# A change to a kernel

A Trainium2 kernel in Tile. Each change is traced through the code before it is run; then its result is given, and at the end why.

## The inputs

From the reference program:

~~~python
kernel_name = 'mk_conv_seq_d4_conv_nchw64_434d3b'
~~~

The reference program's inputs, by name, type and shape:

~~~text
x: float32 [2, 64, 96, 96]
L0_conv_g_w: float32 [64, 64]
L0_conv_g_b: float32 [64]
L0_conv_theta_w: float32 [64, 64]
L0_conv_theta_b: float32 [64]
L0_conv_phi_w: float32 [64, 64]
L0_conv_phi_b: float32 [64]
L0_conv_w_w: float32 [64, 64]
L0_conv_w_b: float32 [64]
L0_conv_bn_gamma: float32 [64]
L0_conv_bn_beta: float32 [64]
L0_conv_bn_mean: float32 [64]
L0_conv_bn_var: float32 [64]
L1_conv_dwh_w: float32 [64, 1, 3, 1]
L1_conv_dwh_b: float32 [64]
L1_conv_dww_w: float32 [64, 1, 1, 3]
L1_conv_dww_b: float32 [64]
L1_conv_conv_w: float32 [64, 64, 1, 1]
L1_conv_conv_b: float32 [64]
L1_conv_bn_g: float32 [64]
L1_conv_bn_b: float32 [64]
L1_conv_bn_m: float32 [64]
L1_conv_bn_v: float32 [64]
L1_conv_ln_g: float32 [64]
L1_conv_ln_b: float32 [64]
L1_conv_in_proj_w: float32 [256, 64]
L1_conv_convd_w: float32 [128, 1, 4]
L1_conv_convd_b: float32 [128]
L1_conv_x_proj_w: float32 [36, 128]
L1_conv_dt_proj_w: float32 [128, 4]
L1_conv_dt_proj_b: float32 [128]
L1_conv_A_log: float32 [128, 16]
L1_conv_Dp: float32 [128]
L1_conv_out_proj_w: float32 [64, 128]
L2_conv_norm_w: float32 [4, 64]
L2_conv_in_proj_w: float32 [4, 256, 64]
L2_conv_conv_w: float32 [4, 128, 1, 4]
L2_conv_conv_b: float32 [4, 128]
L2_conv_x_proj_w: float32 [4, 36, 128]
L2_conv_dt_proj_w: float32 [4, 128, 4]
L2_conv_dt_proj_b: float32 [4, 128]
L2_conv_A_log: float32 [4, 128, 16]
L2_conv_Dp: float32 [4, 128]
L2_conv_out_proj_w: float32 [4, 64, 128]
L2_conv_tlin_w: float32 [128, 64]
L2_conv_tlin_b: float32 [64]
L2_conv_flin_w: float32 [128, 64]
L2_conv_flin_b: float32 [64]
L3_conv_conv_w: float32 [72, 64]
~~~

## The kernel

This version passes the check below. Parts that the changes do not touch are left out, as marked.

~~~python
from contextlib import ExitStack
from types import SimpleNamespace
import numpy as np
import concourse.bass as bass
import concourse.tile as tile
from concourse import mybir
from concourse._compat import with_exitstack
from concourse.masks import make_identity
FP = mybir.dt.float32
AF = mybir.ActivationFunctionType
ALU = mybir.AluOpType
AX = mybir.AxisListType
PSUM = bass.MemoryType.PSUM
P = 128
B, C, H, W = 2, 64, 96, 96
L = H * W
EPS = 1e-5
NB = 512
D_STATE, DT_RANK, D_CONV = 16, 4, 4
HALF = 4 * W
CH = 2 * HALF
SEQS = CH // W
NMAMBA = 5
# ... lines 24 to 35 left out
def offsets(spec):
    at, n = {}, 0
    for name, width in spec:
        at[name] = (n, n + width)
# ... lines 40 to 43 left out
def rows_of(b):
    return slice(b * C, (b + 1) * C)
def setup(ctx, tc, x, cols, mats, dtw):
    nc = tc.nc
    const = ctx.enter_context(tc.tile_pool(name="const", bufs=1))
    big = ctx.enter_context(tc.tile_pool(name="big", bufs=1))
# ... lines 50 to 52 left out
    k.dtw = const.tile([DT_RANK, NMAMBA * P], FP, name="dtw")
# ... lines 54 to 56 left out
    k.xa = big.tile([P, L], FP, name="xa")
    k.xb = big.tile([P, L], FP, name="xb")
    step = L // 6
    for i in range(6):
        nc.sync.dma_start(out=k.xa[:, bass.ts(i, step)], in_=x[:, bass.ts(i, step)])
    k.ident = const.tile([P, P], FP, name="ident")
    make_identity(nc, k.ident)
    k.mean_c = const.tile([P, P], FP, name="mean_c")
# ... lines 65 to 67 left out
    k.eps = const.tile([P, 1], FP, name="eps")
# ... lines 69 to 71 left out
    k.col = lambda name, rows=slice(0, P): k.cols[rows, COL_AT[name][0] : COL_AT[name][1]]
    k.mat = lambda name, rows=slice(0, P): k.mats[rows, MAT_AT[name][0] : MAT_AT[name][1]]
    return k
def batch_norm(k, name, gamma, beta, mean, var, before):
    nc = k.nc
    sd = k.const.tile([P, 1], FP, name=f"{name}_sd")
    scale = k.const.tile([P, 1], FP, name=f"{name}_scale")
    bias = k.const.tile([P, 1], FP, name=f"{name}_bias")
    nc.scalar.activation(sd, k.col(var), AF.Sqrt, bias=k.eps)
    nc.vector.reciprocal(scale, sd)
    nc.vector.tensor_mul(scale, scale, k.col(gamma))
    nc.vector.tensor_sub(bias, k.col(before), k.col(mean))
    nc.vector.scalar_tensor_tensor(bias, bias, scale, k.col(beta), ALU.mult, ALU.add)
    return scale, bias
def layer0(k, x):
    nc, tc = k.nc, k.tc
    scale, bias = batch_norm(k, "bn0", "bn0_gamma", "bn0_beta", "bn0_mean", "bn0_var", "w_b")
    bad = layer0_direct(k, scale, bias)
    with tc.If(nc.values_load(bad, min_val=0, max_val=1) > 0):
        nc.sync.dma_start(out=k.xa, in_=x)
        layer0_general(k, scale, bias)
def layer0_direct(k, scale, bias):
    nc, tc = k.nc, k.tc
    KEYS = L // P
    FW = 3 * NB
    NBLK = L // NB
    low, high = 1e-26, 1e30
    with (
        tc.tile_pool(name="att", bufs=1) as att,
        tc.tile_pool(name="att_e", bufs=6) as ep,
        tc.tile_pool(name="att_w", bufs=2) as wp,
        tc.tile_pool(name="att_f", bufs=2, space=PSUM) as pf,
        tc.tile_pool(name="att_y", bufs=1, space=PSUM) as py,
        tc.tile_pool(name="att_m", bufs=1, space=PSUM) as pm,
    ):
# ... lines 107 to 112 left out
        for b in range(B):
# ... lines 114 to 117 left out
            for i in range(NBLK):
                blk = bass.ts(i, NB)
                p = pf.tile([P, FW], FP, tag="f", name="proj")
                x4 = k.xa[rows, blk].rearrange("p (m n) -> p m n", m=4)
                nc.tensor.matmul(p[:, :NB], lhsT=theta_w[rows].rearrange("p a c -> p (a c)"), rhs=k.xa[rows, blk], start=True, stop=True)
                for j in range(2):
                    nc.tensor.matmul(
                        p[rows_of(j), NB : NB + 2 * P].rearrange("p (m n) -> p m n", m=2),
                        lhsT=k.mat("phi_w", rows),
# ... lines 127 to 130 left out
                for j in range(4):
                    nc.tensor.matmul(
                        p[:, 2 * NB + j * C : 2 * NB + (j + 1) * C],
                        lhsT=k.xa[rows, bass.ts(4 * i + j, P)],
                        rhs=k.mat("g_w", rows),
# ... lines 136 to 138 left out
                nc.scalar.activation(theta[:, blk], p[:, :NB], AF.Identity, bias=k.col("theta_b"))
                nc.vector.tensor_scalar(phi[:, bass.ts(i, 2 * P)], p[:, NB : NB + 2 * P], k.col("phi_b"), None, ALU.add)
                nc.vector.tensor_add(
                    g[:, 4 * i : 4 * i + 4],
                    p[:, 2 * NB : 2 * NB + 4 * C].rearrange("p (j c) -> p j c", j=4),
                    k.mat("g_b").unsqueeze(1).to_broadcast([P, 4, C]),
                )
            def scores(i, pair):
                fs = [pf.tile([P, FW], FP, tag="f", name="f_exp") for _ in range(2)]
                for j in range(6):
                    m = 6 * pair + j
                    at = rows_of(m % 2)
                    nc.tensor.matmul(
                        fs[j // 3][:, bass.ts(j % 3, NB)],
                        lhsT=phi[at, bass.ts(m // 2, P)],
                        rhs=theta[at, bass.ts(i, NB)],
                        start=True,
                        stop=True,
                    )
                es = []
                for f in fs:
                    e = ep.tile([P, FW], FP, tag="e", name="e")
                    nc.scalar.activation(e, f, AF.Exp)
                    es.append(e)
                return es
            def values(y, pair, es):
                for j in range(6):
                    m = 6 * pair + j
                    nc.tensor.matmul(
                        y[rows_of(m % 2)],
                        lhsT=g[:, m, :],
                        rhs=es[j // 3][:, bass.ts(j % 3, NB)],
                        start=m < 2,
                        stop=m >= KEYS - 2,
                    )
            def project(i, acc, ys):
# ... lines 175 to 188 stand in the diff
            NPAIR = KEYS // 6
            steps = [(i, pair) for i in range(NBLK) for pair in range(NPAIR)]
            blocks = {}
            def finish(i, pair, es):
                if pair == 0:
# ... lines 194 to 200 stand in the diff
                if pair == 0:
                    blocks[i] = SimpleNamespace(acc=wp.tile([P, FW], FP, tag="acc", name="acc_e"))
                acc = blocks[i].acc
                es = scores(i, pair)
                if last is not None:
                    finish(*last)
                if pair == 0:
                    nc.vector.tensor_add(acc, es[0], es[1])
                else:
                    for e in es:
                        nc.vector.tensor_add(acc, acc, e)
                last = i, pair, es
                if pair == 1 and i:
                    project(i - 1, blocks[i - 1].acc, blocks[i - 1].ys)
            finish(*last)
            project(NBLK - 1, acc, blocks[NBLK - 1].ys)
        worst = att.tile([P, 1], FP, name="worst")
        nc.vector.tensor_reduce(worst, ok, AX.X, ALU.min)
        bad = k.const.tile([P, 1], mybir.dt.int32, name="bad")
        nc.vector.tensor_scalar(bad, worst, 0.5, None, ALU.is_lt)
        return bad[:1]
def layer0_general(k, scale, bias):
    nc, tc = k.nc, k.tc
    KR = 96
    KEYS = L // P
    FW = 3 * NB
    NBLK = L // NB
    with (
        tc.tile_pool(name="att", bufs=1) as att,
        tc.tile_pool(name="att_e", bufs=3) as ep,
        tc.tile_pool(name="att_w", bufs=2) as wp,
        tc.tile_pool(name="att_f", bufs=2, space=PSUM) as pf,
        tc.tile_pool(name="att_y", bufs=1, space=PSUM) as py,
        tc.tile_pool(name="att_m", bufs=1, space=PSUM) as pm,
    ):
# ... lines 236 to 238 left out
        for b in range(B):
            rows = rows_of(b)
            theta = att.tile([KR, L], FP, tag="theta", name=f"theta{b}")
            phi = att.tile([KR, L], FP, tag="phi", name=f"phi{b}")
            g = k.xb.rearrange("p (m c) -> p m c", m=KEYS)
# ... lines 244 to 247 left out
            for i in range(NBLK):
                blk = bass.ts(i, NB)
                p = pf.tile([P, FW], FP, tag="f", name="proj")
                nc.tensor.matmul(p[:C, :NB], lhsT=k.mat("theta_w", rows), rhs=k.xa[rows, blk], start=True, stop=True)
                nc.tensor.matmul(p[:C, NB : 2 * NB], lhsT=k.mat("phi_w", rows), rhs=k.xa[rows, blk], start=True, stop=True)
                for j in range(4):
                    nc.tensor.matmul(
                        p[:, 2 * NB + j * C : 2 * NB + (j + 1) * C],
                        lhsT=k.xa[rows, bass.ts(4 * i + j, P)],
# ... lines 257 to 267 left out
            def maxima(i):
                pt = pm.tile([P, NB], FP, tag="m", name="maxrow")
                for st in range(4):
                    mx = wp.tile([P, L // FW], FP, tag="mx", name="mx")
                    for mt in range(L // FW):
                        f = pf.tile([P, FW], FP, tag="f", name="f_max")
                        for j in range(3):
                            nc.tensor.matmul(
                                f[:, bass.ts(j, NB)],
                                lhsT=theta[:, bass.ts(4 * i + st, P)],
                                rhs=phi[:, bass.ts(3 * mt + j, NB)],
# ... lines 279 to 281 left out
                        nc.vector.reduce_max(mx[:, mt : mt + 1], f, axis=AX.X)
                    nc.vector.tensor_reduce(negmax[st][:, C : C + 1], mx, AX.X, ALU.max, negate=True)
                    nc.tensor.matmul(pt[: C + 1, bass.ts(st, P)], lhsT=negmax[st], rhs=k.ident, start=True, stop=True)
                nc.vector.tensor_copy(theta[C : C + 1, bass.ts(i, NB)], pt[C : C + 1])
            def attend(i):
                y = py.tile([P, NB], FP, tag="y", name="y_att")
                def values(mt, e):
                    for j in range(3):
                        m = 3 * mt + j
                        nc.tensor.matmul(y, lhsT=g[:, m, :], rhs=e[:, bass.ts(j, NB)], start=m == 0, stop=m == KEYS - 1)
                last = None
                for mt in range(KEYS // 3):
                    f = pf.tile([P, FW], FP, tag="f", name="f_exp")
                    for j in range(3):
                        nc.tensor.matmul(
                            f[:, bass.ts(j, NB)],
                            lhsT=phi[:, bass.ts(3 * mt + j, P)],
                            rhs=theta[:, bass.ts(i, NB)],
                            start=True,
                            stop=True,
                        )
                    e = ep.tile([P, FW], FP, tag="e", name="e")
                    nc.scalar.activation(e, f, AF.Exp)
                    if last is not None:
                        values(*last)
                    last = mt, e
                values(*last)
                inv = wp.tile([C, NB], FP, tag="inv", name="inv")
                nc.vector.reciprocal(inv, y[C:])
                yn = wp.tile([C, NB], FP, tag="yn", name="yn")
                nc.vector.tensor_mul(yn, y[:C], inv)
                return yn
            def project(i, yn):
                po = pm.tile([P, NB], FP, tag="m", name="po_att")
                nc.tensor.matmul(po[rows], lhsT=k.mat("w_w", slice(0, C)), rhs=yn, start=True, stop=True)
                t = wp.tile([P, NB], FP, tag="t", name="t_att")
                nc.scalar.activation(t[rows], po[rows], AF.Identity, bias=bias[rows], scale=scale[rows])
                out = k.xa[rows, bass.ts(i, NB)]
                nc.gpsimd.tensor_add(out, out, t[rows])
            maxima(0)
            yn = None
            for i in range(NBLK):
                if i + 1 < NBLK:
                    maxima(i + 1)
                if yn is not None:
# ... lines 327 to 339 stand in the diff
    t = SimpleNamespace()
    t.member = pool.tile([P, 8], FP, name="member")
    nc.vector.reduce_sum(t.member, k.ident.rearrange("p (g i) -> p i g", i=8), axis=AX.X)
    t.group = pool.tile([P, 2, G], FP, name="group")
    for j in range(2):
        nc.vector.reduce_sum(t.group[:, j], k.ident.rearrange("p (g i) -> p g i", i=8), axis=AX.X)
    t.turned = pool.tile([P, G, G], FP, name="turned")
# ... lines 347 to 410 stand in the diff
        self.k, self.nc, self.t = k, k.nc, tables
        self.wk, self.dram, self.ps_b, self.ps_x, self.ps_y, self.ps_m = wk, dram, ps_b, ps_x, ps_y, ps_m
    def work(self, tag, n=CH, **kw):
        return self.wk.tile([P, n], FP, tag=tag, name=tag, **kw)
    @staticmethod
# ... lines 416 to 479 stand in the diff
        nc.gpsimd.tensor_add(dt, dt, log)
        yield
        yield
        nc.gpsimd.tensor_mul(e, dt, u.xc)
        if not u.carry:
            first = W - 1 if u.rev else 0
            nc.gpsimd.memset(dt.rearrange("p (n t) -> p n t", t=W)[:, :, first : first + 1], 1e30)
        yield
        yield
        u.rows = self.dram.tile([2 * P, 2 * CH], FP, tag="rows", name="rows")
        for j in range(2):
            nc.sync.dma_start(out=u.rows[j * P : (j + 1) * P], in_=both)
    def read(self, u, step):
        u.dtu[step] = self.work("spread", 2 * CH, bufs=6)
        self.nc.sync.dma_start(out=u.dtu[step], in_=u.rows[8 * step : 8 * step + P])
    def decay(self, u, step):
        da = u.dtu[step][:, :CH]
        self.nc.scalar.activation(da, da, AF.Exp, scale=u.w.rates[:, step : step + 1])
    def shared(self, u):
        sides, u.B = self.two(self.ps_b, "b", "B")
        for j, p in enumerate(sides):
            self.nc.tensor.matmul(p, lhsT=u.w.bc[0], rhs=u.xc[:, bass.ts(j, HALF)], start=True, stop=True)
    def scan(self, u, step):
        nc = self.nc
        da, x = u.dtu[step][:, :CH], u.dtu[step][:, CH:]
        _, bx = self.two(self.ps_x, "x", "bx")
        nc.vector.tensor_mul(bx, x, u.B)
        h = u.h[step] = self.work("h", bufs=8)
        way = slice(None, None, -1) if u.rev else slice(None)
        first = u.carry[:, step : step + 1] if u.carry else 0.0
        nc.vector.tensor_tensor_scan(h[:, way], da[:, way], bx[:, way], first, ALU.mult, ALU.add)
        if u.carry:
            nc.gpsimd.tensor_copy(first, h[:, CH - 1 :])
        nc.gpsimd.tensor_mul(h, h, u.C)
# ... lines 514 to 576 stand in the diff
        tc.tile_pool(name="ssm_x", bufs=1, space=PSUM),
# ... lines 578 to 724 stand in the diff
    ):
        pad = wp.tile([P, HP, WP], FP, name="pad")
        nc.scalar.copy(pad[:, 1 : H + 1, 1 : W + 1], img)
        nc.gpsimd.tensor_copy(pad[:, 0:1, 1 : W + 1], img[:, 1:2, :])
        nc.gpsimd.tensor_copy(pad[:, HP - 1 :, 1 : W + 1], img[:, H - 2 : H - 1, :])
# ... lines 730 to 736 stand in the diff
        nc.tensor.matmul(pf, lhsT=gap, rhs=k.mat("filt_w"), start=True, stop=True)
        filt = wp.tile([P, TAPS, G], FP, name="filt")
        nc.scalar.activation(filt, pf.rearrange("p (g t) -> p t g", g=G), AF.Tanh)
        nc.vector.tensor_mul(filt, filt, k.mat("group").unsqueeze(1).to_broadcast([P, TAPS, G]))
        taps = wp.tile([P, TAPS], FP, name="taps")
        nc.vector.reduce_sum(taps, filt, axis=AX.X)
        n = H // 4
        for r in range(0, H, n):
            a = acc[:, r : r + n, :]
            for t in range(TAPS):
                i, j = divmod(t, 3)
                nc.vector.scalar_tensor_tensor(
                    a,
                    pad[:, r + i : r + i + n, j : j + W],
                    taps[:, t : t + 1],
                    img[:, r : r + n, :] if t == 0 else a,
# ... lines 753 to 765 stand in the diff
    return np.concatenate([v, v], axis=0)
MAMBA_ARGS = ("in_proj_w", "conv_w", "conv_b", "x_proj_w", "dt_proj_w", "dt_proj_b", "A_log", "Dp", "out_proj_w")
def laid_out(a):
    vec = {
        n: twice(a[f"L0_conv_{m}"])
        for n, m in (
            ("theta_b", "theta_b"),
            ("phi_b", "phi_b"),
            ("w_b", "w_b"),
            ("bn0_gamma", "bn_gamma"),
            ("bn0_beta", "bn_beta"),
            ("bn0_mean", "bn_mean"),
            ("bn0_var", "bn_var"),
        )
    }
    for n, m in (("bn1_g", "bn_g"), ("bn1_b", "bn_b"), ("bn1_m", "bn_m"), ("bn1_v", "bn_v")):
        vec[n] = twice(a[f"L1_conv_{m}"])
    for n in ("dwh_w", "dww_w", "dwh_b", "dww_b", "conv_b", "ln_g", "ln_b"):
        vec[n] = twice(a[f"L1_conv_{n}"])
    for n in ("tlin_b", "flin_b"):
        vec[n] = twice(a[f"L2_conv_{n}"])
    mat = {n: twice(a[f"L0_conv_{n}"].T) for n in ("theta_w", "phi_w", "g_w", "w_w")}
    mat["g_b"] = np.broadcast_to(a["L0_conv_g_b"], (P, C))
    mat["tlin_w"], mat["flin_w"] = a["L2_conv_tlin_w"], a["L2_conv_flin_w"]
    mat["conv_w"] = np.zeros((P, P), np.float32)
    for b in range(B):
        mat["conv_w"][rows_of(b), rows_of(b)] = a["L1_conv_conv_w"].reshape(C, C).T
    mat["filt_w"] = twice(a["L3_conv_conv_w"].T)
    mat["group"] = np.equal(np.arange(P)[:, None] % C // 8, np.arange(8)).astype(np.float32)
    dtw = []
    for i in range(NMAMBA):
        if i:
            p = {n: a[f"L2_conv_{n}"][i - 1] for n in MAMBA_ARGS}
            vec[f"norm_w{i}"] = twice(a["L2_conv_norm_w"][i - 1])
        else:
            p = {n: a[f"L1_conv_{'convd' + n[4:] if n.startswith('conv') else n}"] for n in MAMBA_ARGS}
        vec[f"convd_w{i}"] = p["conv_w"].reshape(P, D_CONV)
        for n, m in (("convd_b", "conv_b"), ("dt_b", "dt_proj_b"), ("Dp", "Dp")):
            vec[f"{n}{i}"] = p[m].reshape(P, 1)
        vec[f"A_log{i}"] = p["A_log"]
        mat[f"in_w{i}"] = twice(p["in_proj_w"].T)
        mat[f"x_w{i}"] = p["x_proj_w"].T
        mat[f"out_w{i}"] = p["out_proj_w"].T
        dtw.append(p["dt_proj_w"].T)
    return {
        "x": np.ascontiguousarray(a["x"].reshape(P, L)),
        "cols": np.concatenate([vec[n] for n, _ in COLS], axis=1),
        "mats": np.concatenate([mat[n] for n, _ in MATS], axis=1),
        "dtw": np.concatenate(dtw, axis=1),
    }
def kernel(**inputs):
    import concourse.bacc as bacc
    from concourse.bass_utils import run_bass_kernel_spmd
    arrays = laid_out({n: np.asarray(v) for n, v in inputs.items()})
# ... lines 820 to 829 left out
~~~

## The check

Each version is built for the chip and then run in the instruction-level simulator with its race detector on. The run must end, and the outputs must be finite and agree with the reference within bounds. A version can fail by a data race, a semaphore race, a deadlock, NaN or inf, wrong values, a read of memory that it has not written, or a refusal by the build. The simulator fills memory that was never written with NaN and refuses most reads of bytes that still belong to an earlier tile. Tile gives a tile its slot at its first write; tiles of one tag take their slots in the order in which the code first writes them, while other ready work may be reordered; a deadlock over slots is found when the kernel is built.

## Change 1, to the kernel above

~~~diff
--- before.py
+++ after.py
@@ -175,14 +175,14 @@
                 po = pm.tile([P, NB], FP, tag="m", name="sums")
                 for j in range(3):
                     nc.tensor.matmul(po, lhsT=ones, rhs=acc[:, bass.ts(j, NB)], start=j == 0, stop=j == 2)
-                inv = wp.tile([P, NB], FP, tag="inv", name="inv")
+                inv = wp.tile([P, NB], FP, tag="inv", bufs=1, name="inv")
                 nc.vector.scalar_tensor_tensor(ok, po, high, ok, ALU.is_le, ALU.mult)
                 nc.vector.scalar_tensor_tensor(ok, po, low, ok, ALU.is_ge, ALU.mult)
                 nc.vector.reciprocal(inv, po)
                 nc.vector.tensor_mul(inv, inv, ys)
                 po = pm.tile([P, NB], FP, tag="m", name="po_att")
                 nc.tensor.matmul(po[rows], lhsT=k.mat("w_w"), rhs=inv, start=True, stop=True)
-                t = wp.tile([P, NB], FP, tag="t", name="t_att")
+                t = wp.tile([P, NB], FP, tag="t", bufs=1, name="t_att")
                 nc.scalar.activation(t[rows], po[rows], AF.Identity, bias=bias[rows], scale=scale[rows])
                 out = k.xa[rows, bass.ts(i, NB)]
                 nc.gpsimd.tensor_add(out, out, t[rows])
@@ -194,7 +194,7 @@
                     blocks[i].y = py.tile([P, NB], FP, tag="y", name="y_att")
                 values(blocks[i].y, pair, es)
                 if pair == NPAIR - 1:
-                    blocks[i].ys = wp.tile([P, NB], FP, tag="ys", name="ys")
+                    blocks[i].ys = wp.tile([P, NB], FP, tag="ys", bufs=1, name="ys")
                     nc.vector.tensor_copy(blocks[i].ys, blocks[i].y)
             last = None
             for i, pair in steps:
@@ -327,13 +327,18 @@
                     project(i - 1, yn)
                 yn = attend(i)
             project(NBLK - 1, yn)
-def inverse_root(k, wp, mean_square):
-    n = mean_square.shape[1]
-    sd = wp.tile([P, n], FP, tag="sd", name="sd")
-    k.nc.scalar.activation(sd, mean_square, AF.Sqrt, bias=k.eps)
-    inv = wp.tile([P, n], FP, tag="inv", name="inv_sd")
-    k.nc.vector.reciprocal(inv, sd)
-    return inv
+class Carver:
+    def __init__(self, whole):
+        self.whole, self.at = whole, 0
+    def tile(self, shape, dtype, name=None):
+        n = int(np.prod(shape[1:]))
+        t = self.whole[: shape[0], self.at : self.at + n]
+        self.at += n
+        if len(shape) == 3:
+            t = t.rearrange("p (a b) -> p a b", b=shape[2])
+        if len(shape) == 4:
+            t = t.rearrange("p (a b c) -> p a b c", b=shape[2], c=shape[3])
+        return t
 def mamba_tables(k, pool):
     nc = k.nc
     G = P // 8
@@ -347,64 +352,69 @@
     two = t.group.rearrange("p j g -> p (j g)")
     for n in range(G):
         nc.vector.tensor_copy(t.turned[:, n], two[:, G - n : 2 * G - n])
-    twice = pool.tile([P, 2, P], FP, name="twice")
-    nc.vector.tensor_copy(twice, k.ident.unsqueeze(1).to_broadcast([P, 2, P]))
-    twice = twice.rearrange("p j c -> p (j c)")
-    t.gather = [twice[:, P - 8 * n : 2 * P - 8 * n] for n in range(G)]
+    pair = pool.tile([P, 2, P], FP, name="pair")
+    nc.vector.tensor_copy(pair, k.ident.unsqueeze(1).to_broadcast([P, 2, P]))
+    pair = pair.rearrange("p j c -> p (j c)")
+    t.gather = [pair[:, P - 8 * n : 2 * P - 8 * n] for n in range(G)]
+    t.centre = pool.tile([P, P], FP, name="centre")
+    nc.vector.tensor_sub(t.centre, k.ident, k.mean_c)
+    t.placed = pool.tile([P, D_STATE, 8], FP, name="placed")
+    t.rates = pool.tile([P, G, G], FP, name="turned_rates")
     return t
-def mamba_weights(k, pool, ps, tables, i):
+def mamba_weights(k, w, pool, product, tables, i):
     nc = k.nc
-    def product(lhsT, rhs, m, n):
-        p = ps.tile([P, 2 * NB], FP, tag="m", name="mm")
-        nc.tensor.matmul(p[:m, :n], lhsT=lhsT, rhs=rhs, start=True, stop=True)
-        return p[:m, :n]
+    G = P // 8
     a = pool.tile([P, D_STATE], FP, name=f"A{i}")
     nc.scalar.activation(a, k.col(f"A_log{i}"), AF.Exp)
     nc.vector.tensor_scalar_mul(a, a, -1.0)
-    placed = pool.tile([P, D_STATE, 8], FP, tag="placed", name="placed")
     nc.vector.tensor_mul(
-        placed,
+        tables.placed,
         tables.member.unsqueeze(1).to_broadcast([P, D_STATE, 8]),
         a.unsqueeze(2).to_broadcast([P, D_STATE, 8]),
     )
-    G = P // 8
-    all_rates = product(placed.rearrange("p s i -> p (s i)"), tables.group[:, 0], P, G)
-    turned = pool.tile([P, G, G], FP, tag="turned_rates", name="turned_rates")
-    nc.vector.tensor_mul(turned, tables.turned, all_rates.unsqueeze(1).to_broadcast([P, G, G]))
-    rates = pool.tile([P, G], FP, name=f"rates{i}")
-    nc.vector.reduce_sum(rates, turned, axis=AX.X)
+    p = product(tables.placed.rearrange("p s i -> p (s i)"), tables.group[:, 0], P, G)
+    yield
+    nc.vector.tensor_mul(tables.rates, tables.turned, p.unsqueeze(1).to_broadcast([P, G, G]))
+    w.rates = pool.tile([P, G], FP, name=f"rates{i}")
+    nc.vector.reduce_sum(w.rates, tables.rates, axis=AX.X)
     in_w = k.mat(f"in_w{i}")
     if i:
         nc.vector.tensor_scalar_mul(in_w, in_w, k.col(f"norm_w{i}"))
+    yield
     conv_w = k.col(f"convd_w{i}")
-    taps = pool.tile([P, D_CONV, P], FP, name=f"taps{i}")
+    w.taps = pool.tile([P, D_CONV, P], FP, name=f"taps{i}")
     for j in range(D_CONV):
-        row = product(conv_w[:, j : j + 1].to_broadcast([P, P]), k.ident, P, P)
-        nc.vector.tensor_mul(taps[:, j], in_w[:, :P], row)
+        p = product(conv_w[:, j : j + 1].to_broadcast([P, P]), k.ident, P, P)
+        yield
+        nc.vector.tensor_mul(w.taps[:, j], in_w[:, :P], p)
+        yield
     x_w = k.mat(f"x_w{i}")
     low = pool.tile([DT_RANK, P], FP, name=f"low{i}")
-    nc.vector.tensor_copy(low, product(x_w[:, :DT_RANK], k.ident, DT_RANK, P))
-    step = pool.tile([P, P], FP, name=f"step{i}")
-    nc.vector.tensor_copy(step, product(low, k.dtw[:, bass.ts(i, P)], P, P))
+    p = product(x_w[:, :DT_RANK], k.ident, DT_RANK, P)
+    yield
+    nc.vector.tensor_copy(low, p)
+    yield
+    p = product(low, k.dtw[:, bass.ts(i, P)], P, P)
+    yield
+    w.step = pool.tile([P, P], FP, name=f"step{i}")
+    nc.vector.tensor_copy(w.step, p)
+    w.direct = pool.tile([P, P], FP, name=f"direct{i}")
+    nc.vector.tensor_scalar_mul(w.direct, k.ident, k.col(f"Dp{i}"))
+    yield
     bc = pool.tile([P, 2, D_STATE, 8], FP, name=f"bc{i}")
     for j in range(2):
         at = DT_RANK + j * D_STATE
         nc.vector.tensor_copy(bc[:, j], x_w[:, at : at + D_STATE].unsqueeze(2).to_broadcast([P, D_STATE, 8]))
-    return SimpleNamespace(
-        rates=rates,
-        taps=taps,
-        gate_w=in_w[:, P:],
-        step=step,
-        bc=[bc[:, j].rearrange("p s i -> p (s i)") for j in range(2)],
-        conv_b=k.col(f"convd_b{i}"),
-        dt_b=k.col(f"dt_b{i}"),
-        Dp=k.col(f"Dp{i}"),
-        out_w=k.mat(f"out_w{i}"),
-    )
+    w.gate_w = in_w[:, P:]
+    w.bc = [bc[:, j].rearrange("p s i -> p (s i)") for j in range(2)]
+    w.conv_b, w.dt_b = k.col(f"convd_b{i}"), k.col(f"dt_b{i}")
+    w.out_w = k.mat(f"out_w{i}")
+    yield
 class Mamba:
     STEPS = P // 8
-    HEAD = 8
-    TAIL = 5
+    HEAD = 4
+    OUTPUT = 2
+    TAIL = 13
     READ = 4
     DECAY = 2
     def __init__(self, k, tables, wk, dram, ps_b, ps_x, ps_y, ps_m):
@@ -416,64 +426,116 @@
     def two(pool, tag, name):
         p = pool.tile([P, 2 * NB], FP, tag=tag, name=name)
         return [p[:, NB - HALF : NB], p[:, NB : NB + HALF]], p[:, NB - HALF : NB + HALF]
-    def mm(self, lhsT, rhs, rows=slice(0, P)):
+    def product(self, lhsT, rhs, m, n):
+        p = self.ps_m.tile([P, 2 * NB], FP, tag="m", name="mm")[:m, :n]
+        self.nc.tensor.matmul(p, lhsT=lhsT, rhs=rhs, start=True, stop=True)
+        return p
+    def mm(self, terms, rows=slice(0, P)):
         sides, whole = self.two(self.ps_m, "m", "mm")
         for j, p in enumerate(sides):
-            self.nc.tensor.matmul(p[rows], lhsT=lhsT, rhs=rhs[:, bass.ts(j, HALF)], start=True, stop=True)
-        return whole
+            for n, (lhsT, rhs) in enumerate(terms):
+                x = rhs(j)
+                o = p[rows]
+                if len(x.shape) == 3:
+                    o = o.rearrange("p (n t) -> p n t", n=x.shape[1])
+                self.nc.tensor.matmul(o, lhsT=lhsT, rhs=x, start=n == 0, stop=n == len(terms) - 1)
+        return whole[rows]
+    @staticmethod
+    def halves(t):
+        return lambda j: t[:, bass.ts(j, HALF)]
     def convolved(self, u):
         rows = rows_of(u.b)
+        x = u.norm.x[rows]
         sides, whole = self.two(self.ps_m, "m", "conv")
-        xb = self.k.xb[rows]
         for half, p in enumerate(sides):
-            c0 = u.c0 + half * HALF
+            c0 = D_CONV - 1 + half * HALF
             for j in range(D_CONV):
                 lhsT = u.w.taps[rows, D_CONV - 1 - j]
                 flags = dict(start=j == 0, stop=j == D_CONV - 1)
                 if u.carry:
-                    lost = j if c0 == 0 else 0
-                    self.nc.tensor.matmul(p[:, lost:], lhsT=lhsT, rhs=xb[:, c0 + lost - j : c0 + HALF - j], **flags)
+                    self.nc.tensor.matmul(p, lhsT=lhsT, rhs=x[:, c0 - j : c0 + HALF - j], **flags)
                     continue
                 p3 = p.rearrange("p (n t) -> p n t", t=W)
-                x3 = xb[:, c0 : c0 + HALF].rearrange("p (n t) -> p n t", t=W)
+                x3 = x[:, c0 : c0 + HALF].rearrange("p (n t) -> p n t", t=W)
                 late, early = slice(j, W), slice(0, W - j)
                 o, i = (early, late) if u.rev else (late, early)
                 self.nc.tensor.matmul(p3[:, :, o], lhsT=lhsT, rhs=x3[:, :, i], **flags)
         return whole
+    def normed(self, u):
+        nc, n = self.nc, u.norm
+        rows = rows_of(u.b)
+        if n.done:
+            for _ in range(4):
+                yield
+            return
+        n.done = True
+        n.x = self.work("xn", D_CONV - 1 + CH)
+        sq = self.work("sq", bufs=1)[rows]
+        x = n.x[rows, D_CONV - 1 :]
+        mean = self.k.mean_c[rows, rows]
+        if u.carry:
+            p = self.mm([(self.t.centre[rows, rows], self.halves(u.image))], rows)
+            yield
+            nc.scalar.activation(sq, p, AF.Square)
+            nc.scalar.copy(x, p)
+            p = self.mm([(mean, self.halves(sq))], rows)
+        else:
+            yield
+            seq = u.image.shape
+            nc.scalar.activation(sq.rearrange("p (n t) -> p n t", n=seq[1]), u.image, AF.Square)
+            p = self.mm([(mean, self.halves(sq))], rows)
+        yield
+        nc.scalar.activation(sq, p, AF.Ln, bias=self.k.eps[rows])
+        nc.scalar.activation(sq, sq, AF.Exp, scale=-0.5)
+        if u.carry:
+            before = n.x[rows, : D_CONV - 1]
+            if n.before is None:
+                nc.gpsimd.memset(before, 0.0)
+            else:
+                nc.gpsimd.tensor_copy(before, n.before.x[rows, CH:])
+            nc.gpsimd.tensor_mul(x, x, sq)
+        else:
+            split = lambda t: t.rearrange("p (n t) -> p n t", n=seq[1])
+            nc.gpsimd.tensor_mul(split(x), u.image, split(sq))
+        yield
+        if u.carry:
+            nc.scalar.activation(x, x, AF.Identity, bias=self.k.col("ln_b", rows), scale=self.k.col("ln_g", rows))
+        yield
     def head(self, u):
         nc, w = self.nc, u.w
         rows = rows_of(u.b)
+        yield from self.normed(u)
         raw = self.work("raw", 2 * CH, bufs=3)
         u.xc, u.gate = raw[:, :CH], raw[:, CH:]
         p = self.convolved(u)
         yield
         nc.scalar.activation(u.xc, p, AF.Identity, bias=w.conv_b)
-        p = self.mm(w.gate_w[rows], self.k.xb[rows, u.c0 : u.c0 + CH])
+        p = self.mm([(w.gate_w[rows], self.halves(u.norm.x[rows, D_CONV - 1 :]))])
         yield
         nc.scalar.copy(u.gate, p)
         nc.scalar.activation(raw, raw, AF.Silu)
         nc.scalar.preload_act_table_set("natural_log_exp_and_others")
         yield
         yield
-        v = self.mm(w.step, u.xc)
+        v = self.mm([(w.step, self.halves(u.xc))])
         yield
         both = self.work("dtu", 2 * CH, bufs=1)
         dt, e = both[:, :CH], both[:, CH:]
         log, kept = self.work("log", bufs=1), self.work("kept", bufs=1)
         nc.scalar.activation(e, v, AF.Abs, bias=w.dt_b)
         nc.scalar.activation(dt, v, AF.Relu, bias=w.dt_b)
-        p = self.mm(w.bc[1], u.xc)
         yield
         nc.scalar.activation(e, e, AF.Exp, scale=-1.0)
         nc.scalar.activation(kept, e, AF.Identity, bias=1.0)
         nc.scalar.activation(kept, kept, AF.Identity, bias=self.k.minus)
         yield
         nc.scalar.activation(log, e, AF.Ln, bias=1.0)
+        nc.gpsimd.tensor_sub(kept, e, kept)
+        yield
+        p = self.mm([(w.bc[1], self.halves(u.xc))])
+        yield
         u.C = self.work("C")
         nc.scalar.copy(u.C, p)
-        nc.gpsimd.tensor_sub(kept, e, kept)
-        yield
-        yield
         nc.gpsimd.tensor_add(log, log, kept)
         yield
         yield
@@ -514,63 +576,99 @@
     def gather(self, u, step):
         if step == 0:
             u.y_sides, u.y_all = self.two(self.ps_y, "y", "y_ssm")
+            for j, p in enumerate(u.y_sides):
+                self.nc.tensor.matmul(p, lhsT=u.w.direct, rhs=u.xc[:, bass.ts(j, HALF)], start=True, stop=False)
         for j, p in enumerate(u.y_sides):
             self.nc.tensor.matmul(
                 p,
                 lhsT=self.t.gather[step],
                 rhs=u.h[step][:, bass.ts(j, HALF)],
-                start=step == 0,
+                start=False,
                 stop=step == self.STEPS - 1,
             )
     def output(self, u):
-        y = u.y = self.work("yg", bufs=3)
-        self.nc.vector.scalar_tensor_tensor(y, u.xc, u.w.Dp, u.y_all, ALU.mult, ALU.add)
+        y = u.y = self.work("yg")
+        self.nc.scalar.copy(y, u.y_all)
         self.nc.gpsimd.tensor_mul(y, y, u.gate)
-    def run(self, units):
+    def tail(self, u):
+        if not u.last:
+            return
+        rows = rows_of(u.b)
+        p = self.mm([(lhsT, rhs(one)) for one in u.last for lhsT, rhs in one.out], rows)
+        yield
+        if u.lin_b is None:
+            self.nc.scalar.copy(u.image, p)
+        else:
+            p = p.rearrange("p (n t) -> p n t", n=SEQS)
+            self.nc.scalar.activation(u.image, p, AF.Identity, bias=u.lin_b)
+    def run(self, units, first, other):
         for u in units:
             u.dtu, u.h = {}, {}
         steps = [(u, s) for u in units for s in range(self.STEPS)]
         at = lambda n: steps[n] if n < len(steps) else None
         unit = lambda i: units[i] if i < len(units) else None
-        for _ in self.head(units[0]):
+        head = self.head(units[0])
+        for _ in first:
+            for _ in range(3):
+                next(head, None)
+        for _ in head:
             pass
         for n in range(self.READ):
             self.read(*steps[n])
         for n in range(self.DECAY):
             self.decay(*steps[n])
         self.shared(units[0])
-        head = self.head(units[1])
+        heads, tail = [self.head(units[1])], iter(())
         for _ in range(self.STEPS - self.HEAD):
-            next(head)
-        tail = iter(())
+            next(heads[0], None)
         for n, (u, s) in enumerate(steps):
             i = n // self.STEPS
             if s == self.HEAD and unit(i + 2):
-                head = self.head(unit(i + 2))
+                heads = [*heads[-1:], self.head(unit(i + 2))]
             if s == self.TAIL and i:
-                tail = units[i - 1].tail(units[i - 1])
+                tail = self.tail(units[i - 1])
             if at(n + self.READ):
                 self.read(*at(n + self.READ))
             if at(n + self.DECAY):
                 self.decay(*at(n + self.DECAY))
             self.scan(u, s)
-            for late in {3: (), 4: (4,), 5: (4, 3)}.get(s, (3,)):
+            for late in {2: (), 3: (3, 2)}.get(s, (2,)):
                 if n >= late:
                     self.gather(*steps[n - late])
-            if s == 3 and i:
+            if s == self.OUTPUT and i:
                 self.output(units[i - 1])
-            next(head, None)
+            for one in heads:
+                next(one, None)
             next(tail, None)
+            if s in (2, 3, 6, 7, 10, 11):
+                next(other, None)
             if s == self.STEPS - 1 and unit(i + 1):
                 self.shared(unit(i + 1))
-        for late in range(13, 16):
+        for late in (14, 15):
             self.gather(units[-1], late)
         self.output(units[-1])
-        for _ in units[-1].tail(units[-1]):
+        for _ in self.tail(units[-1]):
             pass
-def mamba_pools(tc):
-    return (
-        tc.tile_pool(name="ssm_w", bufs=1),
+def prepare(k):
+    tc = k.tc
+    k.tables = mamba_tables(k, k.const)
+    k.weights = [SimpleNamespace() for _ in range(NMAMBA)]
+    with tc.tile_pool(name="prep_ps", bufs=2, space=PSUM) as ps:
+        def product(lhsT, rhs, m, n):
+            p = ps.tile([P, NB], FP, tag="m", name="mm")[:m, :n]
+            k.nc.tensor.matmul(p, lhsT=lhsT, rhs=rhs, start=True, stop=True)
+            return p
+        for _ in mamba_weights(k, k.weights[0], k.const, product, k.tables, 0):
+            pass
+def layers1_2(k):
+    nc, tc = k.nc, k.tc
+    scale, bias = batch_norm(k, "bn1", "bn1_g", "bn1_b", "bn1_m", "bn1_v", "conv_b")
+    dwh, dww = k.col("dwh_w"), k.col("dww_w")
+    centre = k.const.tile([P, 1], FP, name="dw_centre")
+    dwb = k.const.tile([P, 1], FP, name="dw_b")
+    nc.vector.scalar_tensor_tensor(centre, dwh[:, 1:2], 1.0, dww[:, 1:2], ALU.add, ALU.add)
+    nc.vector.tensor_add(dwb, k.col("dwh_b"), k.col("dww_b"))
+    pools = (
         tc.tile_pool(name="ssm", bufs=2),
         tc.tile_pool(name="ssm_d", bufs=2, space=bass.MemoryType.DRAM),
         tc.tile_pool(name="ssm_b", bufs=1, space=PSUM),
@@ -578,147 +676,99 @@
         tc.tile_pool(name="ssm_y", bufs=1, space=PSUM),
         tc.tile_pool(name="ssm_m", bufs=1, space=PSUM),
     )
-def layer1(k):
-    nc, tc = k.nc, k.tc
-    scale, bias = batch_norm(k, "bn1", "bn1_g", "bn1_b", "bn1_m", "bn1_v", "conv_b")
-    img = [t.rearrange("p (h w) -> p h w", w=W) for t in (k.xa, k.xb)]
-    dwh, dww = k.col("dwh_w"), k.col("dww_w")
-    centre = k.const.tile([P, 1], FP, name="dw_centre")
-    dwb = k.const.tile([P, 1], FP, name="dw_b")
-    nc.vector.scalar_tensor_tensor(centre, dwh[:, 1:2], 1.0, dww[:, 1:2], ALU.add, ALU.add)
-    nc.vector.tensor_add(dwb, k.col("dwh_b"), k.col("dww_b"))
-    nc.vector.tensor_scalar(k.xb, k.xa, centre, dwb, ALU.mult, ALU.add)
-    for src, dst, tap in (
-        (img[0][:, : H - 1], img[1][:, 1:], dwh[:, 0:1]),
-        (img[0][:, 1:], img[1][:, : H - 1], dwh[:, 2:3]),
-        (img[0][:, :, : W - 1], img[1][:, :, 1:], dww[:, 0:1]),
-        (img[0][:, :, 1:], img[1][:, :, : W - 1], dww[:, 2:3]),
-    ):
-        nc.vector.scalar_tensor_tensor(dst, src, tap, dst, ALU.mult, ALU.add)
-    with (
-        tc.tile_pool(name="ln", bufs=2) as wp,
-        tc.tile_pool(name="ln_ps", bufs=2, space=PSUM) as pp,
-    ):
-        for i in range(L // NB):
-            blk = bass.ts(i, NB)
-            seq = k.xa[:, blk]
-            pc = pp.tile([P, NB], FP, tag="pc", name="pc")
-            nc.tensor.matmul(pc, lhsT=k.mat("conv_w"), rhs=k.xb[:, blk], start=True, stop=True)
-            nc.scalar.activation(seq, pc, AF.Relu, bias=bias, scale=scale)
-            mu = pp.tile([P, NB], FP, tag="mu", name="mu")
-            nc.tensor.matmul(mu, lhsT=k.mean_c, rhs=seq, start=True, stop=True)
-            d = wp.tile([P, NB], FP, tag="d", name="d")
-            nc.vector.tensor_sub(d, seq, mu)
-            sq = wp.tile([P, NB], FP, tag="sq", name="sq")
-            nc.scalar.activation(sq, d, AF.Square)
-            var = pp.tile([P, NB], FP, tag="var", name="var")
-            nc.tensor.matmul(var, lhsT=k.mean_c, rhs=sq, start=True, stop=True)
-            nc.gpsimd.tensor_mul(d, d, inverse_root(k, wp, var))
-            nc.scalar.activation(k.xb[:, blk], d, AF.Identity, bias=k.col("ln_b"), scale=k.col("ln_g"))
-    with ExitStack() as pools:
-        ws, *rest = [pools.enter_context(p) for p in mamba_pools(tc)]
-        tables = mamba_tables(k, ws)
-        m = Mamba(k, tables, *rest)
-        w = mamba_weights(k, ws, m.ps_m, tables, 0)
-        carries = []
+    with ExitStack() as stack:
+        m = Mamba(k, k.tables, *[stack.enter_context(p) for p in pools])
+        def first():
+            n = 2 * CH // W
+            x = k.xa.rearrange("p (h w) -> p h w", w=W)
+            for r in range(0, H, n):
+                d = m.work("raw", 2 * CH, bufs=3)
+                d3 = d.rearrange("p (h w) -> p h w", w=W)
+                nc.vector.tensor_scalar(d3, x[:, r : r + n], centre, dwb, ALU.mult, ALU.add)
+                top, end = max(r, 1), min(r + n, H - 1)
+                for src, dst, tap in (
+                    (x[:, top - 1 : r + n - 1], d3[:, top - r :], dwh[:, 0:1]),
+                    (x[:, r + 1 : end + 1], d3[:, : end - r], dwh[:, 2:3]),
+                    (x[:, r : r + n, : W - 1], d3[:, :, 1:], dww[:, 0:1]),
+                    (x[:, r : r + n, 1:], d3[:, :, : W - 1], dww[:, 2:3]),
+                ):
+                    nc.vector.scalar_tensor_tensor(dst, src, tap, dst, ALU.mult, ALU.add)
+                for j, (ps, tag) in enumerate(((m.ps_b, "b"), (m.ps_y, "y"), (m.ps_x, "x"))):
+                    p = ps.tile([P, 2 * NB], FP, tag=tag, name="pc")[:, :NB]
+                    nc.tensor.matmul(p, lhsT=k.mat("conv_w"), rhs=d[:, bass.ts(j, NB)], start=True, stop=True)
+                    out = k.xb[:, r * W + j * NB : r * W + (j + 1) * NB]
+                    nc.scalar.activation(out, p, AF.Relu, bias=bias, scale=scale)
+                yield
+        carver = Carver(k.xa)
+        def joined(which, lin_w, to):
+            p = m.ps_m.tile([P, 2 * NB], FP, tag="m", name="mm")
+            for d in range(2):
+                lhsT = k.mat(f"out_w{which[d]}")
+                nc.tensor.matmul(p[rows_of(d), :P], lhsT=lhsT, rhs=k.ident, start=True, stop=True)
+            yield
+            turned = carver.tile([P, P], FP)
+            nc.vector.tensor_copy(turned, p[:, :P])
+            yield
+            for d in range(2):
+                p = m.product(turned[rows_of(d)], k.mat(lin_w, rows_of(d)), P, C)
+                yield
+                nc.vector.tensor_copy(to[d], p)
+                yield
+            fold = carver.tile([P, 2, C], FP)
+            for d in range(2):
+                nc.vector.tensor_add(fold[:, d], k.ident[:, :C], k.ident[:, C:])
+            p = m.product(fold.rearrange("p a c -> p (a c)"), k.mat(lin_w), P, C)
+            yield
+            nc.vector.tensor_add(to[2], fold[:, 0], p)
+            yield
+        joins = [[carver.tile([P, C], FP) for _ in range(3)] for _ in range(2)]
+        layer2 = (((1, 2), "tlin_w", "tlin_b"), ((3, 4), "flin_w", "flin_b"))
+        def other():
+            for (which, lin_w, _), to in zip(layer2, joins):
+                for i in which:
+                    yield from mamba_weights(k, k.weights[i], carver, m.product, k.tables, i)
+                yield from joined(which, lin_w, to)
+        units = []
         for b in range(B):
-            state = ws.tile([P, D_STATE], FP, name=f"state{b}")
+            rows = rows_of(b)
+            state = k.const.tile([P, D_STATE], FP, name=f"state{b}")
             nc.gpsimd.memset(state, 0.0)
-            carries.append(state)
-        def tail(u):
-            rows = rows_of(u.b)
-            p = m.mm(w.out_w, u.y, rows=rows)
-            yield
-            yield
-            out = k.xa[rows, u.c0 : u.c0 + CH]
-            nc.vector.tensor_add(out, out, p[rows])
-        units = [
-            SimpleNamespace(w=w, b=b, c0=c0, rev=False, carry=carries[b], tail=tail)
-            for c0 in range(0, L, CH)
-            for b in range(B)
-        ]
+            norm = None
+            for c0 in range(0, L, CH):
+                norm = SimpleNamespace(done=False, before=norm)
+                image = k.xb[rows, c0 : c0 + CH]
+                u = SimpleNamespace(w=k.weights[0], b=b, rev=False, carry=state, norm=norm, image=image, lin_b=None)
+                u.out = [
+                    (k.mat("out_w0"), lambda one: m.halves(one.y)),
+                    (k.ident[rows, rows], lambda one: m.halves(one.image)),
+                ]
+                u.last = [u]
+                units.append(u)
+        for (which, _, lin_b), to, order in zip(layer2, joins, ("p (t n) -> p n t", "p (n t) -> p n t")):
+            xs = k.xb.rearrange(order, n=W)
+            for b in range(B):
+                rows = rows_of(b)
+                for n in range(0, W, SEQS):
+                    norm = SimpleNamespace(done=False)
+                    image = xs[rows, n : n + SEQS, :]
+                    pair = []
+                    for d in range(2):
+                        u = SimpleNamespace(w=k.weights[which[d]], b=b, rev=d == 1, carry=None, norm=norm)
+                        u.image, u.lin_b, u.last = image, k.col(lin_b, rows), ()
+                        u.out = [(to[d], lambda one: m.halves(one.y))]
+                        pair.append(u)
+                    half = lambda one: lambda j: one.image[:, j * SEQS // 2 : (j + 1) * SEQS // 2, :]
+                    pair[1].out.append((to[2][rows], half))
+                    pair[1].last = pair
+                    units += pair
         with tc.manual_schedule():
-            m.run(units)
-def layer2(k):
-    for i, (lin_w, lin_b) in enumerate((("tlin_w", "tlin_b"), ("flin_w", "flin_b"))):
-        bi_mamba(k, (1 + 2 * i, 2 + 2 * i), along_h=not i, lin_w=lin_w, lin_b=lin_b)
-def bi_mamba(k, which, along_h, lin_w, lin_b):
-    nc, tc = k.nc, k.tc
-    order = "p (t n) -> p n t" if along_h else "p (n t) -> p n t"
-    xs = k.xa.rearrange(order, n=W)
-    with (
-        tc.tile_pool(name="rms", bufs=2) as wp,
-        tc.tile_pool(name="rms_ps", bufs=2, space=PSUM) as pp,
-    ):
-        n = HALF // W
-        for i in range(L // HALF):
-            blk = bass.ts(i, HALF)
-            sq = wp.tile([P, HALF], FP, tag="sq", name="sq")
-            nc.scalar.activation(sq, k.xa[:, blk], AF.Square)
-            ms = pp.tile([P, NB], FP, tag="ms", name="ms")
-            nc.tensor.matmul(ms[:, :HALF], lhsT=k.mean_c, rhs=sq, start=True, stop=True)
-            inv = inverse_root(k, wp, ms[:, :HALF])
-            if along_h:
-                out = k.xb.rearrange("p (w h) -> p h w", h=H)[:, bass.ts(i, n), :]
-                split = "p (h w) -> p h w"
-                nc.vector.tensor_mul(
-                    out, k.xa[:, blk].rearrange(split, h=n), inv.rearrange(split, h=n)
-                )
-            else:
-                nc.vector.tensor_mul(k.xb[:, blk], k.xa[:, blk], inv)
-    with ExitStack() as pools:
-        ws, *rest = [pools.enter_context(p) for p in mamba_pools(tc)]
-        tables = mamba_tables(k, ws)
-        m = Mamba(k, tables, *rest)
-        w = [mamba_weights(k, ws, m.ps_m, tables, i) for i in which]
-        join = []
-        turned = ws.tile([P, P], FP, name="turned")
-        p = m.ps_m.tile([P, 2 * NB], FP, tag="m", name="mm")
-        for d in range(2):
-            nc.tensor.matmul(p[rows_of(d), :P], lhsT=w[d].out_w, rhs=k.ident, start=True, stop=True)
-        nc.vector.tensor_copy(turned, p[:, :P])
-        for d in range(2):
-            p = m.ps_m.tile([P, 2 * NB], FP, tag="m", name="mm")
-            nc.tensor.matmul(p[:, :C], lhsT=turned[rows_of(d)], rhs=k.mat(lin_w, rows_of(d)), start=True, stop=True)
-            join.append(ws.tile([P, C], FP, name=f"join{d}"))
-            nc.vector.tensor_copy(join[d], p[:, :C])
-        fold = ws.tile([P, 2, C], FP, name="fold")
-        for d in range(2):
-            nc.vector.tensor_add(fold[:, d], k.ident[:, :C], k.ident[:, C:])
-        both = ws.tile([P, C], FP, name="both")
-        p = m.ps_m.tile([P, 2 * NB], FP, tag="m", name="mm")
-        nc.tensor.matmul(p[:, :C], lhsT=fold.rearrange("p a c -> p (a c)"), rhs=k.mat(lin_w), start=True, stop=True)
-        nc.vector.tensor_copy(both, p[:, :C])
-        def no_tail(u):
-            yield
-        def tail(u):
-            rows = rows_of(u.b)
-            n = HALF // W
-            x = xs[rows, u.c0 // W : u.c0 // W + SEQS, :]
-            sides, q = m.two(m.ps_m, "m", "lin")
-            for j, p in enumerate(sides):
-                for d, one in enumerate((u.forward, u)):
-                    nc.tensor.matmul(p[rows], lhsT=join[d], rhs=one.y[:, bass.ts(j, HALF)], start=d == 0, stop=False)
-                p3 = p[rows].rearrange("p (n t) -> p n t", n=n)
-                nc.tensor.matmul(p3, lhsT=both[rows], rhs=x[:, j * n : (j + 1) * n], start=False, stop=True)
-            yield
-            yield
-            q3 = q[rows].rearrange("p (n t) -> p n t", n=SEQS)
-            nc.vector.scalar_tensor_tensor(x, q3, k.col(lin_b, rows), x, ALU.add, ALU.add)
-        units = []
-        for c0 in range(0, L, CH):
-            for b in range(B):
-                f = SimpleNamespace(w=w[0], b=b, c0=c0, rev=False, carry=None, tail=no_tail)
-                r = SimpleNamespace(w=w[1], b=b, c0=c0, rev=True, carry=None, tail=tail, forward=f)
-                units += [f, r]
-        with tc.manual_schedule():
-            m.run(units)
+            m.run(units, first(), other())
 def layer3(k, out):
     nc, tc = k.nc, k.tc
     G, TAPS = 8, 9
     HP, WP = H + 2, W + 2
-    img = k.xa.rearrange("p (h w) -> p h w", w=W)
-    acc = k.xb.rearrange("p (h w) -> p h w", w=W)
+    img = k.xb.rearrange("p (h w) -> p h w", w=W)
+    acc = k.xa.rearrange("p (h w) -> p h w", w=W)
     with (
         tc.tile_pool(name="fil", bufs=1) as wp,
         tc.tile_pool(name="fil_ps", bufs=1, space=PSUM) as pp,
@@ -730,7 +780,7 @@
         nc.gpsimd.tensor_copy(pad[:, :, 0:1], pad[:, :, 2:3])
         nc.gpsimd.tensor_copy(pad[:, :, WP - 1 :], pad[:, :, WP - 3 : WP - 2])
         total = wp.tile([P, 1], FP, name="total")
-        nc.vector.reduce_sum(total, k.xa, axis=AX.X)
+        nc.vector.reduce_sum(total, k.xb, axis=AX.X)
         gap = wp.tile([P, P], FP, name="gap")
         nc.vector.tensor_scalar(gap, k.mean_c, total, float(C) / L, ALU.mult, ALU.mult)
         pf = pp.tile([P, G * TAPS], FP, name="pf")
@@ -753,13 +803,13 @@
                     ALU.mult,
                     ALU.add,
                 )
-            nc.sync.dma_start(out=out[:, r * W : (r + n) * W], in_=k.xb[:, r * W : (r + n) * W])
+            nc.sync.dma_start(out=out[:, r * W : (r + n) * W], in_=k.xa[:, r * W : (r + n) * W])
 @with_exitstack
 def conv_seq_kernel(ctx: ExitStack, tc: tile.TileContext, x, cols, mats, dtw, out):
     k = setup(ctx, tc, x, cols, mats, dtw)
+    prepare(k)
     layer0(k, x)
-    layer1(k)
-    layer2(k)
+    layers1_2(k)
     layer3(k, out)
 def twice(v):
     v = v.reshape(C, -1)
~~~

### Trace

1. Hunks, in order.
 - `inv`, `t` and `ys` in `wp` drop to bufs=1.
 - `inverse_root` is replaced by `Carver`, which slices `k.xa`.
 - `mamba_tables` gains `centre`, `placed` and `rates`.
 - `mamba_weights` becomes a generator with `yield`s and takes `product` as a parameter.
 - `HEAD`=4, `OUTPUT`=2, `TAIL`=13.
 - `mm` takes terms. `normed` is added (tags `xn`, `sq`). `convolved` reads `u.norm.x`.
 - `gather` folds in `direct`. `tail` is rewritten. `run` takes `first` and `other`.
 - `prepare` and `layers1_2` replace layers 1 and 2. Layer 3 swaps xa and xb.

2. Does `ys` with one slot stall layer 0? ys(i) is written by `finish(*last)` at (i+1, 0), is read by `project(i)` at (i+1, 1), and ys(i+1) comes at (i+2, 0). One slot is enough. `inv` and `t` live inside one `project`. Closed by `if pair == 1 and i: project(i - 1, ...)`.

3. Space. ssm: raw 18432, spread 36864, h 24576, dtu 6144, log and kept 6144, C 6144, yg 6144, xn 2×3084=6168, sq 3072, giving 113688 B. xa and xb add 73728. Visible const: mats 9744, cols 572, dtw 2560, ident and mean 1024, tables 4256, weights 0 4736, states 128, small tiles about 352, giving 23372. The sum is 210788 B against about 212992 (the Trainium skill's SBUF page gives roughly 208 KiB usable). It fits narrowly. The lines that make `theta`, `phi` and `g` in `layer0_direct` are left out, so that total cannot be formed.
 PSUM: tags b, x, y and m are 4 KiB each at bufs=1, which makes 8 banks. `prep_ps` closes before layer 0.

4. Carver: six joins of 64 columns are 384. Each weight set is 16+16+512+128+128+128+256=1184, four sets 4736. Turned and fold twice are 512. The total is 5632, under 9216. `first` reads xa in all six bands before the step loop, and `other` writes it only inside that loop. No overlap.

5. Schedule of heads. Layer 1 `normed` yields four times, so the next number of head(i+2) maps to steps of unit i as 1 at s=4, 5 at s=8, 12 at s=15, then 13 at s=0 of unit i+1, 20 at s=7. The DMA to `rows` is in next 20; `read` of that unit starts at s=12. In order.
 `raw`, 3 slots: raw(i+2) is first written at s=9, after `output(i-1)` at s=2. Fine, and `direct` reads `u.xc` before that unit's output.
 `xn`, 2 slots: xn(i+2) is first written at s=5 of unit i, when xn(i) was last read long before. Fine. `n.before.x[rows, CH:]` is columns 768 to 770, the last three of 771, already affine. Correct.

6. The single `m` slot (`tc.tile_pool(name="ssm_m", bufs=1, space=PSUM)`). A head holds it s4→5, 5→6, 8→9, 9→10, 12→13, and 0→1 of the next unit. `tail` holds 13→14, taken after the head's read at s13. `other` runs at `if s in (2, 3, 6, 7, 10, 11)`, after heads and tail. Its product may therefore be held only 2→3, 6→7 or 10→11: the odd call must allocate and the even call must read. Does the generator keep that parity?

7. Yields of `mamba_weights`: after the rates product 1; after in_w 2; taps `p = product(...)`/`yield`/mul/`yield` four times, 3 to 10; low product 11; `tensor_copy(low, p)` 12; step product 13; step and direct 14; the closing `yield` after `w.out_w` 15. Fifteen is odd. For weight 1, products fall on calls 1, 3, 5, 7, 9, 11, 13, all odd. Call 15 only copies `bc`. Call 16 returns from that generator and enters weight 2 at its rates product: an even call.

8. Calls are six per unit, so call 13 is unit 2 s=2, call 16 is s=7, call 17 is s=10, call 18 is s=11, call 19 is unit 3 s=2. The call 16 product is held over s7→s10, while the head writes `conv` in the same slot at s=8. The vector engine can still reach the s=10 read: scans 8 to 10 use decays and B already issued, and h has 8 slots. This one only delays PE if engines run their own streams.

9. Call 18 (s=11) writes the tap 0 product of weight 2. Its reader, `nc.vector.tensor_mul(w.taps[:, j], in_w[:, :P], p)`, is in call 19, at unit 3 s=2. In between, PE meets `v = self.mm([(w.step, ...)])` at unit 2 s=12 (head next 9), which needs the m slot. Behind it on PE is `self.shared(unit(i + 1))` at s=15, which makes B for unit 3. On DVE, ahead of the tap multiply, stands `scan` of unit 3 s=0 with `nc.vector.tensor_mul(bx, x, u.B)`, which reads that B. So: PE's `v` waits for the slot; the slot waits for the DVE tap multiply; that stands behind scan (3, 0); scan (3, 0) waits for PE's `shared`, behind `v`. ACT adds a second loop: its read of `v` at s=13 blocks the decay for (3, 0), issued at s=14. The cycle closes.

10. Could reordering break it? The tap multiply depends only on p and in_w, so a free scheduler could hoist it above scan (3, 0). The run is inside `with tc.manual_schedule():`, whose body is not printed; the name and the hand-placed steps indicate that written order is kept. In the replaced code no m tile is written between another's write and read, so it gives no evidence that such overlap is tolerated.

11. Remaining places. `gather`: direct has start=True, the rest start=False, so the bits are cleared once per bank. `tail`'s output rows and lhsT/rhs partitions agree. Layer 2 images come from xb, which layer 1's tails write before. Layer 3 reads xb and accumulates into xa after the run. `fold` and `turned` inputs all start at partition 0. No other fault seen.

12. Weighing: the slot cycle in steps 7 to 9 is fixed by yield counts and is met on every in-order schedule; values and space look sound. The forecast is a deadlock over the `m` slot, found at build, with the remaining doubt being whether the builder may hoist the tap multiply.

Verdict before the run: it deadlocks (chance of passing: 20 in 100).

### Result

The version deadlocked.

~~~text
DeadlockException: Deadlock detected!
Tile mm_24180 (needed by I-24181, InstMatmult from kernel.py::441) is waiting for a slot of tag 'm' of pool 'ssm_m' (bufs=1); all of that tag's slots are held by mm_24167.
Tile spread_24263 (needed by I-24264, InstDMACopy from kernel.py::556) is waiting for a slot of tag 'spread' (without tag= or offset=, a tile's tag is its name) of pool 'ssm' (bufs=6); all of that tag's slots are held by spread_24169, spread_24183, spread_24204, spread_24219, spread_24235, spread_24249.
If the tiles on a line above must be live at the same time, raise bufs= for their tag or give some of them another tag.
  line 876, in kernel: with tile.TileContext(nc) as tc:
~~~

## Trying a fix

Steps 7 to 9 found this. `mm_24167` is call 18's tap product, `mm_24180` the head's `v`; `spread_24169` to `spread_24249` wait behind scan (3, 0), and `spread_24263` finds no slot. A repair needs an even yield count; the closing `yield` guards no product.

~~~diff
--- before.py
+++ after.py
@@ -410,5 +410,4 @@
     w.conv_b, w.dt_b = k.col(f"convd_b{i}"), k.col(f"dt_b{i}")
     w.out_w = k.mat(f"out_w{i}")
-    yield
 class Mamba:
     STEPS = P // 8
~~~

`mamba_weights` now yields 14 times and `joined` 8, so every product in `other` falls on an odd call and its reader on the next: held 2→3, 6→7 or 10→11, clear of heads and tails. All 72 calls end within 12 units, before unit 22 starts the head of unit 24. The `bc` copies, which need no slot, share a call with the next product. The remaining risk is the narrow SBUF total or a value fault that the deadlock hid. Chance of passing: 84 in 100.

The patched version passed the check.

The run confirms that 14 yields in `mamba_weights` with 8 in `joined` build without the deadlock and give right values, and that the narrow SBUF total holds; the patched version was not run on a chip. The patch cures the fault for the check: each product is now read before the next user of the `m` slot. It gives up only the separate call for the `bc` copies, and `joined` needs no mending. The try's words that a repair needs an even yield count are too narrow: what is needed is that no reader of an `m` tile stands behind work that waits for a later user of the slot, and an even count is one way to that.

## Why change 1 failed

The deciding rule comes from `tc.tile_pool(name="ssm_m", bufs=1, space=PSUM)`: the next `m` tile waits for the slot until the last one has been read. Writing it earlier in the code only delays, unless the reader stands behind work that itself waits for the later tile; here the tap multiply stood behind scan (3, 0), which waited for `shared`, behind `v`. Calls of `other` fall at `s in (2, 3, 6, 7, 10, 11)`, so products on odd calls with readers on the even calls that follow keep clear of this, across generators too. Before the change, `mamba_weights` ran ahead of `m.run`, and each product was read before the next one was written.

On a chip. The build stops while the instructions are being ordered, so no program exists and nothing reaches a chip.

The trace in hindsight. Steps 7 to 9 decided it and hold. Step 6 was too strict in saying that a product may be held only 2→3, 6→7 or 10→11: the call 16 product of step 8 is held outside those spans and closes no cycle. Step 10 rested on the unprinted body of `manual_schedule`; the result bears out that the tap multiply is not hoisted out of the cycle. Step 8's judgement that the call 16 product only delays fits the message, whose waiting `m` tile is an `mm` tile and not a `conv` tile. Step 3 left layer 0's total open; the patched version, with the same tiles, shows that it fits.

To carry over. When a generator's yields interleave its use of a one-slot PSUM tag with other users at fixed steps, count its yields and check that each product is read before the next user's step, also after one generator hands over to the next. Where one is not, under `tc.manual_schedule()` check whether its reader stands behind work, on any engine, that waits for that next user: if so it is a deadlock, otherwise a delay.
